# A change to a kernel

A Trainium2 kernel in raw Bass. Each change is traced through the code before it is run; then its result is given, and at the end why.

## The inputs

The reference program's inputs, by name, type and shape:

~~~text
x: float32 [50000, 128]
src: int32 [25000]
dst: int32 [25000]
edge_type_32: int32 [25000]
edge_weight: float32 [25000]
L0_gnn_Wk: float32 [128, 128]
L0_gnn_bk: float32 [128]
L0_gnn_Wq: float32 [128, 128]
L0_gnn_bq: float32 [128]
L0_gnn_Wv: float32 [128, 128]
L0_gnn_bv: float32 [128]
L0_gnn_rel_att: float32 [8, 16]
L0_gnn_rel_msg: float32 [8, 16, 16]
L1_gnn_w_loop: float32 [128, 128]
L1_gnn_w_bases: float32 [8, 128, 128]
L1_gnn_w_rel_coef: float32 [32, 8]
L1_gnn_att_l_w: float32 [1, 128]
L1_gnn_w_bias: float32 [128]
L1_gnn_bn_gamma: float32 [128]
L1_gnn_bn_beta: float32 [128]
~~~

## The kernel

This version passes the check below. Parts that the changes do not touch are left out, as marked.

~~~python
# ... lines 1 to 4 stand in the diff
ACT = mybir.ActivationFunctionType
AX = mybir.AxisListType
F32 = mybir.dt.float32
BF16 = mybir.dt.bfloat16
I32 = mybir.dt.int32
NODES = 50000
EDGES = 25000
D = 128
# ... lines 13 to 15 left out
BASES = 8
P = 128
T = -(-EDGES // P)
G = 4
NG = T // G
# ... lines 21 to 33 left out
XS = 3
LEAD = 3
XM = 4
CLEAR_FROM = 20
# ... lines 38 to 43 stand in the diff
DEEP = 8
FILL = 8
# ... lines 46 to 55 left out
class Turn:
    def __init__(self, i, k):
        self.i, self.k = i, k
        self.g = UNROLL * i + k
        self.starts = isinstance(i, int) and i == 0
        self.last = isinstance(i, int) and self.g == NG - 1
        self.np = LASTP if self.last else P
# ... lines 63 to 92 left out
class Chain:
    def __init__(self, eng, sem):
        self.eng, self.sem, self.n = eng, sem, 0
    def __call__(self, ins):
        self.n += 1
        ins.then_inc(self.sem, 1)
        self.eng.wait_ge(self.sem, self.n)
class LoopChain:
    def __init__(self, eng, sem, per, turn):
        self.eng, self.sem, self.per, self.turn, self.n = eng, sem, per, turn, 0
    def __call__(self, ins, wait=True):
        self.n += 1
        ins.then_inc(self.sem, 1)
        if wait:
            self.wait(self.n)
    def wait(self, n):
        self.eng.wait_ge(self.sem, self.turn * self.per + n)
    def end(self):
        assert self.n == self.per, (self.n, self.per)
def program(nc, x, src, dst, near, rel, ew, wk, wk_t, bk, wq_t, bq, wv, bv, rel_att, rel_msg, w_loop, w_bases,
# ... lines 113 to 118 left out
    def sb(name, shape, dt=F32, c=ctx):
        return c.enter_context(nc.sbuf_tensor(name, shape, dt))
    with ctx:
        rows = sb("rows", [P, T + 2, D])
# ... lines 123 to 142 left out
        valid = sb("valid", [P, T + 1])
# ... lines 144 to 156 left out
        scrap = sb("scrap", [P, 4])
        wq_sb = sb("wq_sb", [D, D])
        wkv_sb = sb("wkv_sb", [D, 2 * D])
        bq_parts = sb("bq_parts", [3, D], BF16)
        bkv_parts = sb("bkv_parts", [3, 2 * D], BF16)
# ... lines 162 to 164 left out
        base_att = sb("base_att", [D, BASES])
        coef_blocks = sb("coef_blocks", [P, G * BASES])
        vec_rows = sb("vec_rows", [3, 3, D])
        centre_row = sb("centre_row", [3, D])
# ... lines 169 to 192 stand in the diff
    def rows(a, b):
        for j in range(a, b):
            last = nc.vector.bn_stats(st[0:np, j, :], x[0:np, j, :])
        return last
    def combine():
        tt(p[:, 2, 0:n], s[:, :, 1], s[:, :, 4], ALU.add)
        tt(p[:, 1, 0:n], s[:, :, 2], s[:, :, 5], ALU.add)
        return tt(p[:, 0, 0:n], s[:, :, 1], s[:, :, 4], ALU.subtract)
# ... lines 201 to 206 left out
    (rows, combine, square), finish = row_stats_steps(nc, st, part, np, x, n)
# ... lines 208 to 211 left out
def split3(nc, m, link, out, x, t):
    f, b = t
    n = x.shape[-1]
    f, b, pick = f[:, 0:n], b[:, :, 0:n], m["ident"]
    cp, tt = nc.vector.tensor_copy, nc.vector.tensor_tensor
    link(cp(b[:, 0, :], x))
    link(tt(f, x, b[:, 0, :], ALU.subtract))
    link(cp(b[:, 1, :], f))
    link(tt(f, f, b[:, 1, :], ALU.subtract))
    link(cp(b[:, 2, :], f))
# ... lines 222 to 236 stand in the diff
            return new_sem(name)
        edge_i = sb("edge_i", [P, 3, T], I32)
        near_i = sb("near_i", [P, 2], I32)
        iota_i = sb("iota_i", [P, RELS], I32)
# ... lines 241 to 265 stand in the diff
            n_edges = 0
# ... lines 267 to 290 left out
            sp.dma_start(ends_all[:, :, :], ends_dram.partition_broadcast(P)).then_inc(s_ends_in, 16)
        @block.scalar
        def _(act):
            act.wait_ge(s_zero, 1)
            for h in range(HEADS):
                a, b = h * DK, (h + 1) * DK
                act.dma_start(msg_blocks[a:b, a:b], m["rel_msg"][h]).then_inc(s_blocks, 16)
# ... lines 298 to 301 left out
        def _(pool):
# ... lines 303 to 317 left out
            nc.gpsimd.affine_select(out=carried_by[:, :], in_=carried_by[:, :], compare_op=ALU.is_gt, fill=0.0,
                                    base=0, pattern=[[1, P]], channel_multiplier=-1).then_inc(s_pool_done, 1)
        @block.vector
        def _(dve):
            link = Chain(dve, s_dve)
            ts, tt, cp = nc.vector.tensor_scalar, nc.vector.tensor_tensor, nc.vector.tensor_copy
            dve.wait_ge(s_edges, 16 * 5)
            cp(dst_x[:, 1:T + 1], edge_i[:, 1, :])
            cp(dst_x[:, 0:1], near_i[:, 0:1])
            cp(dst_x[:, T + 1:T + 2], near_i[:, 1:2])
            cp(m["rel_f"][:, :], edge_i[:, 2, :])
            cp(gather_idx[:, :, 0:G], edge_i[:, 0, :].rearrange("p (g j) -> p g j", j=G))
            link(cp(ends[:, 0:1], edge_i[:, 1, 0:1]))
# ... lines 331 to 336 stand in the diff
            cp(more[:, 0:T - 1], equal[:, 1:T])
# ... lines 338 to 341 left out
            ts(m["pen_headed"][:, :], equal[:, 0:1], -1.0, NONE, ALU.add, ALU.mult)
            link(cp(m["more_c"][:, :], more[:, :]))
# ... lines 344 to 359 left out
            link(tt(pen_same[0][:, 0:T], t0[:, 0:T], head_end[:, :], ALU.mult))
            link(nc.vector.reduce_sum(valid[:, T:T + 1], pen_same[0][:, 0:T], AX.X))
            link(ts(t1[:, 0:T], t1[:, 0:T], -1.0, 1.0, ALU.mult, ALU.add))
            link(tt(valid[:, 0:T], t0[:, 0:T], t1[:, 0:T], ALU.mult))
            ts(t0[:, 0:T], dst_x[:, 1:T + 1], float(NODES), None, ALU.is_lt)
            link(ts(t0[:, T:T + 1], dst_x[:, 1:2], float(NODES), None, ALU.is_lt))
            link(tt(valid[:, :], valid[:, :], t0[:, :], ALU.mult))
            ts(t0[:, 0:T], dst_x[:, 1:T + 1], float(-NODES), None, ALU.add)
            link(ts(t0[:, T:T + 1], dst_x[:, 1:2], float(-NODES), None, ALU.add))
            link(tt(t0[:, :], t0[:, :], valid[:, :], ALU.mult))
# ... lines 370 to 375 stand in the diff
            link(tt(t1[:, 0:T], t1[:, 0:T], head_end[:, :], ALU.mult))
            link(nc.vector.reduce_sum(part[:, 0:1], t1[:, 0:T], AX.X))
            link(tt(part[:, 0:1], part[:, 0:1], part[:, 1:2], ALU.add))
            cp(m["head_idx"][:, :], part[:, 0:1])
            dve.wait_ge(s_ends_in, 16)
            flat = ends_all[:, :, :].rearrange("p q c -> p (q c)")
            for q, mine in enumerate((dst_x[:, 1:2], dst_x[:, T:T + 1])):
                ts(same[q][:, :], flat, mine, None, ALU.is_equal)
            link(ts(base_tmp[:, 0:P], ends_all[:, :, 0], dst_x[:, T:T + 1], None, ALU.is_equal))
# ... lines 385 to 401 stand in the diff
            pe.wait_ge(s_blocks, 16 * N_BLOCKS)
            pe.wait_ge(s_pool_done, 1)
            mm = nc.tensor.matmul
            mm(ps[:, 0, 0:D], m["ones_row"][:, :], att_row[:, :], start=True, stop=True)
            mm(ps[:, 1, 0:D], wv_nat[:, :], msg_blocks[:, :], start=True, stop=True)
            mm(ps[0:3, 2, 0:D], bv_col[:, :].to_broadcast([D, 3]), msg_blocks[:, :], start=True, stop=True)\
                .then_inc(s_mm, 1)
class Count:
    def __init__(self, eng, sem):
        self.eng, self.sem, self.n = eng, sem, 0
    def __call__(self, ins):
        self.n += 1
        ins.then_inc(self.sem, 1)
        return self.n
    def wait(self, n):
        self.eng.wait_ge(self.sem, n)
# ... lines 418 to 455 left out
def flow0(nc, m):
    rows, ident, att, coef = m["rows"], m["ident"], m["att"], m["coef"]
# ... lines 458 to 464 stand in the diff
            return new_sem(f"{name}_f")
        def sems(name, n=2):
            return [sem(f"{name}{k}_") for k in range(n)]
# ... lines 468 to 502 left out
        ps_s = c.enter_context(nc.psum_tensor("ps_s_f", [P, 512], F32))
# ... lines 504 to 508 left out
        q_done, q_used = sem("q_done"), sem("q_used")
        kv_done, v_copied, k_used = (sems(n, KV) for n in ("kv_done", "v_copied", "k_used"))
        t_full, t_free = sems("t_full"), sems("t_free")
        x_in, x_out = sems("x_in", XS), sems("x_out", XS)
        x_stats, x_sd_ready, x_scale, x_normed, s_dve, s_att, s_grown, s_exp, s_weights = (sem(n) for n in (
            "x_stats", "x_sd_ready", "x_scale", "x_normed", "dve", "att", "grown", "exp", "weights"))
        xd_in, kept = sems("xd_in", 4), sems("kept", 4)
        summed, kept_first, stats_ready, sd_ready, scale_ready, normed, hot_ready, small_full, small_read = (
            sem(n) for n in ("summed", "kept_first", "stats_ready", "sd_ready", "scale_ready", "normed", "hot_ready",
                             "small_full", "small_read"))
# ... lines 519 to 525 stand in the diff
            return table[d * CHUNK:d * CHUNK + x_part(d) * CH, :].rearrange("(p j) d -> p j d", j=CH)
        def turn_of(g):
# ... lines 528 to 533 stand in the diff
                    if u > 0:
                        pool.wait_ge(t_full[e], ends_before(i - 2, e) + 1)
# ... lines 536 to 545 left out
            def scatter(col):
# ... lines 547 to 550 left out
                ).then_inc(sent, 16)
# ... lines 552 to 565 left out
            pool.wait_ge(sent, 16 * (T + 1))
        @block.sync
        def _(sp):
            def load_x(d):
                if d >= XS:
                    sp.wait_ge(x_out[d % XS], 16 * (d // XS))
                sp.dma_start(xin[0:x_part(d), d % XS, :, :], x_chunk(m["x"], d)).then_inc(x_in[d % XS], 16)
# ... lines 573 to 577 left out
            def keep(g):
                sp.wait_ge(summed, G * (g + 1))
                sp.dma_start(m["sums_table"][:, 1 + G * g:1 + G * g + G, :], turn_of(g)).then_inc(kept[g % 4], 16)
            def save(g):
                sp.wait_ge(normed, g + 1)
# ... lines 583 to 588 stand in the diff
                sp.dma_start(x_chunk(m["delta_table"], d), rows[0:np, 0:1, :].to_broadcast([np, CH, D]))\
                    .then_inc(s_cleared, 16)
# ... lines 591 to 614 left out
            sp.dma_start(m["xd_kept"][1][:, T, :], rows[:, FIX, :]).then_inc(s_saved, 16)
            sp.wait_ge(s_saved, 16 * (NG + 1))
            sp.wait_ge(s_cleared, 16 * NG)
        @block.tensor
        def _(pe):
# ... lines 620 to 691 left out
            def gather_parts(n, h):
                pe.wait_ge(s_mine, n + 1)
                for k in range(h):
                    for q in range(2):
# ... lines 696 to 701 stand in the diff
                    turn_ends(i + 1)
                if i < NG:
# ... lines 704 to 715 left out
        def _(act):
# ... lines 717 to 750 left out
            def normalise(g, n):
                act.wait_ge(scale_ready, g + 1)
                if g < NG:
                    act.wait_ge(kept[g % 4], 16 * (g // 4 + 1))
                    if g < NG - 1:
                        act.wait_ge(summed, G * (g + 1) + 1)
# ... lines 757 to 814 left out
        def _(dve):
            tt, ts, stt, cp = (nc.vector.tensor_tensor, nc.vector.tensor_scalar, nc.vector.scalar_tensor_tensor,
# ... lines 817 to 824 left out
            def x_measure(d):
                s, np = d % XS, x_part(d)
                dve.wait_ge(x_in[s], 16 * (d // XS + 1))
# ... lines 828 to 909 left out
            def across_begin():
# ... lines 911 to 916 left out
                cp(mine[:, 0, 1, 0:HEADS], tops[:, s, :, PIECE_W[-1] - 1]).then_inc(s_mine, 1)
# ... lines 918 to 920 left out
                tt(part[:, :, :], mine[:, 0, :, 0:HEADS], whole[:, 0, :, 0:HEADS], ALU.subtract).then_inc(s_part, 1)
            def across_end():
# ... lines 923 to 930 left out
                cp(mine[:, 1, 1, HEADS:HEADS + 1], deg[:, T - 1:T]).then_inc(s_mine, 1)
# ... lines 932 to 964 left out
            def sum_step(k):
# ... lines 966 to 975 left out
                if t is not None and t > 0 and t in PIECE_FROM:
                    dve.wait_ge(summed, G * t)
# ... lines 978 to 980 left out
                if p is not None:
                    dve.wait_ge(summed, G * (p + 1))
# ... lines 983 to 989 left out
                for j in range(G):
                    if t is not None:
                        if j == 0:
                            mark.wait(weighed)
                        else:
                            dve.wait_ge(summed, G * t + j)
                        stt(row_at(rows, G * t + j), before, m["cont"][:, G * t + j:G * t + j + 1],
                            row_at(rows, G * t + j), ALU.mult, ALU.add).then_inc(summed, 1)
# ... lines 998 to 1005 left out
                if t is not None:
                    if t >= 2:
                        dve.wait_ge(t_full[1], hots_before(t - 2) + 1)
                    tt(hot[:, t % 2, :, :], m["iota_rel"][:, :].unsqueeze(1).to_broadcast([P, G, RELS]),
                       m["rel_f"][:, G * t:G * t + G].unsqueeze(2).to_broadcast([P, G, RELS]), ALU.is_equal)\
                        .then_inc(hot_ready, 1)
# ... lines 1012 to 1017 stand in the diff
                x_scales(d)
            for i in range(LAST_TURN):
# ... lines 1020 to 1037 left out
                if STEP_AT.get(i) == NG - 1:
                    dve.wait_ge(summed, G * NG)
                    cp(tail[:, :], rows[:, T, :]).then_inc(s_tail, 1)
                    dve.wait_ge(s_tail, 1)
                    tt(of_heads(tail[:, :]), of_heads(tail[:, :]),
                       part[:, 1, :].unsqueeze(2).to_broadcast([P, HEADS, DK]), ALU.mult).then_inc(s_scaled, 1)
            dve.wait_ge(s_head, 16)
            link(tt(of_heads(head[:, :]), of_heads(head[:, :]),
                    part[:, 0, :].unsqueeze(2).to_broadcast([P, HEADS, DK]), ALU.mult))
            dve.wait_ge(s_carried, 1)
            link(tt(rows[:, FIX, :], ps_qkv[:, 0, 0, :], head[:, :], ALU.add))
            mark.wait(residual(NG, rows[:, FIX:FIX + 1, :], 1))
            row_stats(nc, link, st[:, NG % 2, :, :], mv[:, NG % 2, :, :], P, z[:, NG % 4, :, :], 1)\
                .then_inc(stats_ready, 1)
# ... lines 1052 to 1064 stand in the diff
            return new_sem(f"{name}_g")
        def sems(name, n=2):
            return [sem(f"{name}{k}_") for k in range(n)]
        def ps(name, shape):
            return c.enter_context(nc.psum_tensor(f"{name}_g", shape, F32))
        ends = sb("gathered", [P, 4, G, D])
        ends_t = sb("gathered_t", [P, 2, G * P])
        bases_sb = sb("bases_sb", [D, BASES * D + BASES])
        by_t = sb("carried_by_t", [P, P])
        sel = sb("sel", [P, 2, G, BASES])
# ... lines 1075 to 1096 left out
        ps_xd, ps_dd, ps_g = ps_x[:, 0:D], ps_x[:, D:2 * D + 1], ps_x[:, 2 * D + 1:3 * D + 2]
        ps_o = ps_p[:, 1, 2, :]
        fetched, turned, turned_sb, score_done, begun, row_done = (
            sems("fetched", 4), *(sems(n) for n in ("turned", "turned_sb", "score_done", "begun", "row_done")))
        based = [sems(f"based{h}_") for h in range(3)]
        p_free = [sems(f"p_free{h}_") for h in range(3)]
        x_in, grammed = sems("x_in"), sems("grammed")
        xd_in, used, masked, kept = (sems(n, 4) for n in ("xd_in", "used", "masked", "kept"))
        s_bases, by_turned, by_sb, l_carried, s_dve, s_ones, summed, s_grown, s_exp, s_weights = (sem(n) for n in (
# ... lines 1106 to 1112 stand in the diff
            return ps_p[:, j % 2, b // 3, b % 3 * D:(b % 3 + 1) * D]
        def turn_of(g):
            return rows[:, 1 + G * g:1 + G * g + G, :]
# ... lines 1116 to 1119 left out
        @block.gpsimd
        def _(pool):
            def scatter(col):
                nc.gpsimd.indirect_dma_start(
                    out=m["delta_table"][:, :],
                    out_offset=bass.IndirectOffsetOnAxis(ap=scatter_idx[:, col:col + 1], axis=0),
                    in_=rows[:, 1 + col, :], in_offset=None, bounds_check=NODES - 1, oob_is_err=False,
                ).then_inc(sent, 16)
            def scatter_turns(i):
                for g in SUMS_AT.get(i, ()):
# ... lines 1130 to 1138 stand in the diff
                        in_offset=bass.IndirectOffsetOnAxis(ap=gather_idx[:, i, j:j + 1], axis=0),
                    ).then_inc(fetched[i % 4], 16)
# ... lines 1141 to 1151 left out
            pool.wait_ge(sent, 16 * (T + 1))
        @block.sync
        def _(sp):
            def load_x(d):
                if d >= 2:
                    sp.wait_ge(grammed[d % 2], d // 2)
                sp.dma_start(xg[0:x_part(d), d % 2, :, 0:D], m["x1_table"][d * CHUNK:d * CHUNK + x_part(d) * CH, :]
                             .rearrange("(p j) d -> p j d", j=CH)).then_inc(x_in[d % 2], 16)
            def load_end(g):
                if g >= 4:
                    sp.wait_ge(used[g % 4], g // 4)
                sp.dma_start(xd[:, g % 4, :, :], m["xd_kept"][1][:, G * g:G * g + G, :]).then_inc(xd_in[g % 4], 16)
# ... lines 1164 to 1171 stand in the diff
                for g in SUMS_AT.get(i, ()):
                    load_end(g)
# ... lines 1174 to 1177 left out
        @block.tensor
        def _(pe):
            mm = nc.tensor.matmul
            def turn_rows(i):
                pe.wait_ge(fetched[i % 4], 64 * (i // 4 + 1))
                if i > 0:
                    pe.wait_ge(turned_sb[(i - 1) % 2], (i - 1) // 2 + 1)
# ... lines 1185 to 1187 left out
            def by_bases(i, j):
                n = i * (G // 2) + j // 2
                if j == 0:
                    pe.wait_ge(turned_sb[i % 2], i // 2 + 1)
                for k in range(3):
                    if n > 0:
                        pe.wait_ge(p_free[k][j % 2], n)
                    elif j == 1 and k == 2:
                        pe.wait_ge(s_dve, CARRIED)
# ... lines 1197 to 1201 left out
            def gram(i, j):
                s, np = i % 2, x_part(i)
                if j == 0:
                    pe.wait_ge(x_in[s], 16 * (i // 2 + 1))
# ... lines 1206 to 1209 left out
            def products(g, n=G):
# ... lines 1211 to 1213 left out
                for j in range(n):
                    add(ps_xd, xd[:, s4, j, :], delta[:, s4, j, 0:D])
                    last = add(ps_dd, delta[:, s4, j, 0:D], delta[:, s4, j, :])
                last.then_inc(used[s4], 1)
            def zeros(start):
                out = ps_x[:, 0:3 * D + 2]
                return mm(out, ident[:, :], rows[:, 0, 0:1].to_broadcast([P, 3 * D + 2]), start=start,
                          stop=not start, skip_group_check=True)
            def gather_parts(n):
                pe.wait_ge(s_mine, n + 1)
                for q in range(2):
# ... lines 1225 to 1230 stand in the diff
            mm(ps_o[:, P:P + BASES], by_t[:, :], m["logits_fix"][:, :], start=True, stop=True)\
                .then_inc(l_carried, 1)
# ... lines 1233 to 1255 left out
            zeros(False).then_inc(s_stats, 1)
        @block.scalar
        def _(act):
            def turned_out(i):
# ... lines 1260 to 1262 left out
                nc.scalar.activation(ends_t[:, i % 2, :], ps_t[:, :], ACT.Copy).then_inc(turned_sb[i % 2], 1)
# ... lines 1264 to 1271 left out
            def mask(g, j):
                s4, t = g % 4, G * g + j
                if j == 0:
                    if g >= 4:
                        act.wait_ge(used[s4], g // 4)
                    act.wait_ge(summed, G * (g + 1))
                nc.scalar.activation(delta[:, s4, j, 0:D], rows[:, 1 + t, :], ACT.Copy, scale=m["valid"][:, t:t + 1])
                if j == G - 1:
                    nc.scalar.activation(delta[:, s4, :, D], m["valid"][:, G * g:G * g + G], ACT.Copy)\
# ... lines 1281 to 1283 left out
            def grown_exp(n):
# ... lines 1285 to 1290 stand in the diff
                share = len(work) // G
# ... lines 1292 to 1307 left out
        def _(dve):
            tt, ts, stt, cp = (nc.vector.tensor_tensor, nc.vector.tensor_scalar, nc.vector.scalar_tensor_tensor,
# ... lines 1310 to 1313 left out
            def opening():
                dve.wait_ge(by_turned, 1)
                cp(by_t[:, :], ps_o[:, 0:P]).then_inc(by_sb, 1)
# ... lines 1317 to 1372 left out
            def across():
# ... lines 1374 to 1376 left out
                cp(mine[:, 0, 1:2], tops[:, s, w - 1:w]).then_inc(s_mine, 1)
                boundary(0, m["pen_same"], ALU.max, ALU.add)
                tt(part[:, :], mine[:, 0, :], whole[:, 0, :], ALU.subtract).then_inc(s_part, 1)
            def across_end():
# ... lines 1381 to 1385 left out
                cp(mine[:, 1, 1:2], own[:, 1:2]).then_inc(s_mine, 1)
# ... lines 1387 to 1395 left out
            def chain(g, j, weighed):
                t = G * g + j
                if t > 0:
                    dve.wait_ge(summed, t)
# ... lines 1400 to 1403 left out
                stt(rows[:, 1 + t, :], rows[:, t, :], by, rows[:, 1 + t, :], ALU.mult, ALU.add).then_inc(summed, 1)
# ... lines 1405 to 1408 left out
            def join(i, j):
                dve.wait_ge(p_free[2][j % 2], i * (G // 2) + j // 2 + 1)
                tt(rows[:, 1 + G * i + j, :], even[:, j % 2, :], odd[:, j % 2, :], ALU.add).then_inc(row_done[j % 2], 1)
# ... lines 1412 to 1419 left out
            def body(i):
# ... lines 1421 to 1426 left out
                for j in range(G):
# ... lines 1428 to 1450 left out
                    logits_at[i] = mark(tt(sel[:, s, j, :], ps_p[:, j % 2, 2, 2 * D:2 * D + BASES], dst_logits[:, t, :],
# ... lines 1452 to 1455 left out
                        score_of(i - 1, picked)
# ... lines 1457 to 1466 stand in the diff
            weights_end(NC - 2)
# ... lines 1468 to 1476 left out
            dve.wait_ge(summed, T)
            ts(tail[:, :], rows[:, T, :], part[:, 1:2], None, ALU.mult).then_inc(s_scaled, 1)
# ... lines 1479 to 1481 left out
            tt(rows[:, FIX, :], ps_t[:, 3 * P:4 * P], head[:, :], ALU.add).then_inc(s_fix, 1)
            dve.wait_ge(used[fix4], NG // 4)
            dve.wait_ge(s_fix, 1)
            cp(delta[:, fix4, 0, D:D + 1], m["valid"][:, T:T + 1])
            ts(delta[:, fix4, 0, 0:D], rows[:, FIX, :], m["valid"][:, T:T + 1], None, ALU.mult)\
                .then_inc(masked[fix4], 1)
            dve.wait_ge(s_stats, 1)
            cp(m["gram_sb"][:, :], ps_g[:, 0:D + 1])
            cp(m["xd_sb"][:, :], ps_xd)
# ... lines 1491 to 1497 stand in the diff
            return new_sem(f"{name}_c")
# ... lines 1499 to 1507 left out
        mu = sb("mu", [3, D])
        ps_rows = c.enter_context(nc.psum_tensor("ps_rows_c", [P, 512], F32))
        ps_outer = c.enter_context(nc.psum_tensor("ps_outer_c", [P, 2, 512], F32))
        ps_cw = c.enter_context(nc.psum_tensor("ps_cw_c", [P, 512], F32))
# ... lines 1512 to 1522 stand in the diff
            ts(cross[:, :], m["xd_sb"][:, :], 1.0 / NODES, None, ALU.mult)
            link(stt(own[:, :], m["dd_sb"][:, 0:D], 1.0 / NODES, m["ident"][:, :], ALU.mult, ALU.mult))
# ... lines 1525 to 1528 left out
            link(tt(mu[:, :], ps_rows[0:3, D:2 * D], m["vec_rows"][:, 0, :], ALU.add))
            link(tt(mu[:, :], mu[:, :], d_row[:, :], ALU.add))
            link(tt(m["centre_row"][:, :], m["vec_rows"][:, 0, :], mu[:, :], ALU.subtract))
            dve.wait_ge(s_outer, 1)
            tt(cov[:, :], gram_n[:, :], ps_outer[:, 0, 0:D], ALU.subtract).then_inc(s_cov, 1)
            link(tt(cross[:, :], cross[:, :], ps_outer[:, 1, 0:D], ALU.subtract))
            dve.wait_ge(s_cw, 1)
            link(stt(cw[:, :], cross[:, :], 2.0, ps_cw[:, 0:D], ALU.mult, ALU.add))
            link(tt(cw[:, :], cw[:, :], m["wloop_sb"][:, :], ALU.mult))
            tt(cw[:, :], cw[:, :], own[:, :], ALU.add).then_inc(s_cw_sb, 1)
            link(tt(mu[:, :], d_row[:, :], d_row[:, :], ALU.mult))
            dve.wait_ge(s_var, 1)
            tt(m["var_row"][:, :], ps_var[0:3, 0:D], mu[:, :], ALU.subtract)
# ... lines 1542 to 1547 stand in the diff
            mm(ps_rows[0:3, 2 * D:3 * D], mean_d[:, :].to_broadcast([D, 3]), m["ident"][:, :], start=True, stop=True)\
                .then_inc(s_row, 1)
# ... lines 1550 to 1555 left out
            mm(ps_var[0:3, 0:D], m["ones_col"][:, :].to_broadcast([P, 3]), cw[:, :], start=True, stop=True)\
                .then_inc(s_var, 1)
def output_stats_steps(nc, st, part, diff, var, x, n):
    tt, stt = nc.vector.tensor_tensor, nc.vector.scalar_tensor_tensor
    halves = st.rearrange("p n (h k) -> p n k h", h=2)
    def rows(a, b):
# ... lines 1562 to 1564 left out
    def sums():
        return nc.vector.tensor_reduce(part[:, 0:2, :].rearrange("p k n -> p n k"), halves[:, :, 1:3, :], AX.X, ALU.add)
# ... lines 1567 to 1572 left out
        return tt(var, diff, part[:, 1, :], ALU.add)
    return rows, sums, differences, square, finish
# ... lines 1575 to 1581 stand in the diff
            return [new_sem(f"{name}_o{k}") for k in range(n)]
        def ps(name, shape):
            return c.enter_context(nc.psum_tensor(f"{name}_o", shape, F32))
        def space(n, slots):
            return rows[:, 4 * CH * n:(4 * n + slots) * CH, :].rearrange("p (s j) d -> p s j d", s=slots)
        x1, delta, z, y = space(0, DEEP), space(2, DEEP), space(4, 4), space(5, 4)
        split_f = sb("split_f", [3, 2 * D])
        split_b = sb("split_b", [3, 3, 2 * D], BF16)
# ... lines 1590 to 1602 left out
        ps_t = ps("ps_t", [P, 2, G * P])
        ps_u = ps("ps_u", [P, 2, CH, D])
        ps_a = ps("ps_a", [P, 512])
        ps_m = ps("ps_m", [P, 512])
        mv = ps_m[:, 0:4 * CH * 3].rearrange("p (s k j) -> p s k j", s=4, k=3)
        turned, turned_sb, lin = (sems(n) for n in ("turned", "turned_sb", "lin"))
        x_in, x_used, d_in, d_scaled = (sems(n, DEEP) for n in ("x_in", "x_used", "d_in", "d_scaled"))
        zed, sd_ready, scale_ready, normed, x_out = (
# ... lines 1611 to 1617 stand in the diff
            def load(t):
# ... lines 1619 to 1621 left out
                sp.dma_start(x1[0:t.np, s8, :, :], m["x1_table"][ds(t.g * CHUNK, t.np * CH), :]
                             .rearrange("(p j) d -> p j d", j=CH)).then_inc(x_in[s8], 16)
                if u8 > 0:
# ... lines 1625 to 1630 stand in the diff
            mm = nc.tensor.matmul
            def turn_rows(t):
                s, s8 = t.slot(), t.g % DEEP
                pe.wait_ge(x_in[s8], 16 * (t.g // DEEP + 1))
                for h in range(2):
                    pe.wait_ge(turned_sb[h], t.g)
# ... lines 1637 to 1639 left out
            def body(t):
# ... lines 1641 to 1645 left out
                for h in range(2):
                    pe.wait_ge(turned_sb[h], t.g + 1)
# ... lines 1648 to 1660 left out
        def _(act):
            def turned_out(t):
                s, u = t.slot(), t.uses()
                act.wait_ge(lin[s], u)
                for h in range(2):
                    act.wait_ge(turned[h], t.g + 1)
                    nc.scalar.activation(x1_t[:, s, h * G * P:(h + 1) * G * P], ps_t[:, h, :], ACT.Copy)\
                        .then_inc(turned_sb[h], 1)
# ... lines 1669 to 1686 left out
            def step(t, p, pp):
# ... lines 1688 to 1690 left out
                    normalise(pp, 0, CH // 2)
                if p:
# ... lines 1693 to 1698 stand in the diff
            each_turn(lambda t: step(t, t.prev(), t.prev() and t.prev().prev()))
            step(None, LAST, LAST.prev())
# ... lines 1701 to 1703 left out
        @block.vector
        def _(dve):
            link = Chain(dve, s_rows)
            ts, tt, stt = nc.vector.tensor_scalar, nc.vector.tensor_tensor, nc.vector.scalar_tensor_tensor
            ts(r[:, 0, :], m["var_row"][:, :], EPS, None, ALU.add).then_inc(s_sqrt, 1)
# ... lines 1709 to 1776 left out
        @block.gpsimd
        def _(pool):
            def scale(t):
                s8, u8 = t.g % DEEP, t.g // DEEP
                pool.wait_ge(d_in[s8], 16 * (u8 + 1))
                for j in range(0, CH, 2):
# ... lines 1783 to 1788 stand in the diff
    import numpy as np
    import concourse.bacc as bacc
    from concourse.bass_utils import run_bass_kernel_spmd as run
# ... lines 1792 to 1813 left out
~~~

## The check

Each version is built for the chip and then run in the instruction-level simulator with its race detector on. The run must end, and the outputs must be finite and agree with the reference within bounds. A version can fail by a data race, a semaphore race, a deadlock, NaN or inf, wrong values, a read of memory that it has not written, or a refusal by the build. The simulator fills memory that was never written with NaN and refuses most reads of bytes that still belong to an earlier tile.

## Change 1, to the kernel above

~~~diff
--- before.py
+++ after.py
@@ -1,4 +1,4 @@
-from contextlib import ExitStack, contextmanager
+from contextlib import ExitStack
 import concourse.bass as bass
 from concourse import mybir
 ALU = mybir.AluOpType
@@ -38,6 +38,7 @@
 FIRST_STEP = 24
 CARRIED = 2
 BEHIND = 5
+RENEW_AT = 14
 STEP_EVERY = 2
 EARLY_STEPS = (NG - FIRST_STEP) // STEP_EVERY + 1
 DRAIN = 4
@@ -169,24 +170,28 @@
         var_row = sb("var_row", [3, D])
         logits_fix = sb("logits_fix", [P, BASES])
         dst_logits = sb("dst_logits", [P, T, BASES])
-        m = dict(locals())
-        setup(nc, m)
-        flow0(nc, m)
-        m["gram_sb"] = sb("gram_sb", [P, D + 1])
-        m["xd_sb"] = sb("xd_sb", [D, D])
-        m["dd_sb"] = sb("dd_sb", [D, D + 1])
-        flow1(nc, m)
-        centre(nc, m)
-        output(nc, m)
-@contextmanager
-def phase_sems(nc):
-    made = []
-    def sem(name):
-        made.append(nc.alloc_semaphore(name))
-        return made[-1]
-    yield sem
-    nc.clear_and_free_semaphores(made)
-    nc.all_engine_barrier()
+        first_sems, later_sems = Semaphores(nc), Semaphores(nc)
+        with nc.Block() as block:
+            m = dict(locals())
+            with ExitStack() as c:
+                setup(nc, m, c)
+                flow0(nc, m)
+            m["gram_sb"] = sb("gram_sb", [P, D + 1])
+            m["xd_sb"] = sb("xd_sb", [D, D])
+            m["dd_sb"] = sb("dd_sb", [D, D + 1])
+            flow1(nc, m)
+            centre(nc, m)
+            output(nc, m)
+        later_sems.clear()
+        nc.all_engine_barrier()
+class Semaphores:
+    def __init__(self, nc):
+        self.nc, self.made = nc, []
+    def __call__(self, name):
+        self.made.append(self.nc.alloc_semaphore(name))
+        return self.made[-1]
+    def clear(self):
+        self.nc.clear_and_free_semaphores(self.made)
 def row_stats_steps(nc, st, part, np, x, n):
     s, p = st[0:np, 0:n, :], part[0:np]
     tt = nc.vector.tensor_tensor
@@ -222,15 +227,15 @@
     link(nc.vector.tensor_scalar(out, b[:, 0, :], pick[0:3, 0:1], None, ALU.mult))
     for k in (1, 2):
         link(nc.vector.scalar_tensor_tensor(out, b[:, k, :], pick[0:3, k:k + 1], out, ALU.mult, ALU.add))
-def setup(nc, m):
+def setup(nc, m, c):
     (dst_x, cont, more, pen_cont, pen_more, stops, in_first, in_last, inside, pen_first, pen_last, head_end, valid,
      apart, same, pen_same, ident) = (m[n] for n in (
         "dst_x", "cont", "more", "pen_cont", "pen_more", "stops", "in_first", "in_last", "inside", "pen_first",
         "pen_last", "head_end", "valid", "apart", "same", "pen_same", "ident"))
     gather_idx, scatter_idx, carried_by, rows = m["gather_idx"], m["scatter_idx"], m["carried_by"], m["rows"]
     ends_dram = nc.dram_tensor("ends_dram", [P, 2], F32).ap()
-    with ExitStack() as c:
-        new_sem = c.enter_context(phase_sems(nc))
+    with ExitStack() as only_here:
+        new_sem = m["first_sems"]
         def sb(name, shape, dt=F32):
             return c.enter_context(nc.sbuf_tensor(name, shape, dt))
         def sem(name):
@@ -241,25 +246,25 @@
         step_i = sb("step_i", [P, T], I32)
         part_i = sb("part_i", [P, 1], I32)
         part = sb("part", [P, 2])
-        bases = sb("bases", [D, BASES * D])
-        split_f = sb("split_f", [3, 2 * D])
+        bases = rows[:, T - 12:T - 4, :].rearrange("p t d -> p (t d)")
+        split_f = rows[0:3, T - 24:T - 22, :].rearrange("p t d -> p (t d)")
         split_b = sb("split_b", [3, 3, 2 * D], BF16)
-        equal = sb("equal", [P, T + 1])
-        t0 = sb("t0", [P, T + 1])
-        t1 = sb("t1", [P, T + 1])
+        equal, t0, t1 = (rows[:, T - a:T - a + 2, :].rearrange("p t d -> p (t d)")[:, 0:T + 1] for a in (30, 28, 26))
         ends = sb("ends", [P, 2])
-        ends_all = sb("ends_all", [P, P, 2])
-        wv_nat = sb("wv_nat", [D, D])
-        msg_blocks = sb("msg_blocks", [D, D])
-        bias3 = sb("bias3", [3, 3, D])
+        ends_all = rows[:, T - 22:T - 20, :].rearrange("p t d -> p (t d)").rearrange("p (q c) -> p q c", c=2)
+        wv_nat, msg_blocks = rows[:, T - 31, :], rows[:, T - 32, :]
+        bias3 = rows[0:3, T - 35:T - 32, :]
         bv_col = sb("bv_col", [D, 1])
         att_row = sb("att_row", [1, D])
-        base_tmp = sb("base_tmp", [D, BASES * D])
-        ps = c.enter_context(nc.psum_tensor("ps_setup", [P, 3, 512], F32))
+        base_tmp = rows[:, T - 20:T - 12, :].rearrange("p t d -> p (t d)")
+        att_all = rows[:, T - 36, :]
+        ps = only_here.enter_context(nc.psum_tensor("ps_setup", [P, 3, 512], F32))
         s_zero, s_blocks, s_edges, s_weights = sem("s_zero"), sem("s_blocks"), sem("s_edges"), sem("s_weights")
         s_pool, s_pool_done, s_dve, s_mm = (sem(n) for n in ("s_pool", "s_pool_done", "s_dve", "s_mm"))
         s_ends, s_ends_out, s_ends_in = (sem(n) for n in ("s_ends", "s_ends_out", "s_ends_in"))
-        block = c.enter_context(nc.Block())
+        s_setup = m["s_setup"] = sem("s_setup")
+        m["s_pool_done"] = s_pool_done
+        block = m["block"]
         N_BLOCKS = HEADS + G
         @block.sync
         def _(sp):
@@ -331,6 +336,7 @@
             cp(ends[:, 1:2], edge_i[:, 1, T - 1:T]).then_inc(s_ends, 1)
             link(ts(t0[:, 0:T], dst_x[:, 1:T + 1], float(NODES - 1), None, ALU.min))
             link(cp(gather_idx[:, :, G:2 * G], t0[:, 0:T].rearrange("p (g j) -> p g j", j=G)))
+            m["index_ready"] = s_dve, link.n
             link(tt(equal[:, :], dst_x[:, 0:T + 1], dst_x[:, 1:T + 2], ALU.is_equal))
             nc.vector.memset(cont[:, 0:1], 0.0)
             cp(cont[:, 1:T], equal[:, 1:T])
@@ -370,6 +376,14 @@
             link(ts(t0[:, :], t0[:, :], float(NODES), None, ALU.add))
             link(cp(scatter_idx[:, 0:T + 1], t0[:, :]))
             dve.wait_ge(s_pool_done, 1)
+            dve.wait_ge(s_mm, 1)
+            cp(att_all[:, :], ps[:, 0, 0:D])
+            cp(m["wkv_sb"][:, D:2 * D], ps[:, 1, 0:D])
+            link(cp(bias3[:, 1, :], ps[0:3, 2, 0:D]))
+            t = (split_f, split_b)
+            split3(nc, m, link, m["bkv_parts"][:, :], bias3[:, 0:2, :].rearrange("p a d -> p (a d)"), t)
+            split3(nc, m, link, m["bq_parts"][:, :], bias3[:, 2, :], t)
+            m["parts_ready"] = s_dve, link.n
             cp(m["iota_rel"][:, :], iota_i[:, :])
             cp(part[:, 1:2], part_i[:, :])
             link(cp(t1[:, 0:T], step_i[:, :]))
@@ -385,17 +399,11 @@
             link(tt(carried_by[:, :], carried_by[:, :], base_tmp[:, 0:P], ALU.mult))
             for q in range(2):
                 ts(pen_same[q][:, :], same[q][:, :], -1.0, FAR, ALU.add, ALU.mult)
-            dve.wait_ge(s_mm, 1)
             link(tt(base_tmp[:, :].rearrange("i (b o) -> i b o", b=BASES),
                     bases[:, :].rearrange("i (b o) -> i b o", b=BASES),
-                    ps[:, 0, 0:D].unsqueeze(1).to_broadcast([D, BASES, D]), ALU.mult))
+                    att_all[:, :].unsqueeze(1).to_broadcast([D, BASES, D]), ALU.mult))
             nc.vector.tensor_reduce(m["base_att"][:, :], base_tmp[:, :].rearrange("i (b o) -> i b o", b=BASES),
-                                    AX.X, ALU.add)
-            cp(m["wkv_sb"][:, D:2 * D], ps[:, 1, 0:D])
-            link(cp(bias3[:, 1, :], ps[0:3, 2, 0:D]))
-            t = (split_f, split_b)
-            split3(nc, m, link, m["bkv_parts"][:, :], bias3[:, 0:2, :].rearrange("p a d -> p (a d)"), t)
-            split3(nc, m, link, m["bq_parts"][:, :], bias3[:, 2, :], t)
+                                    AX.X, ALU.add).then_inc(s_setup, 1)
         @block.tensor
         def _(pe):
             pe.wait_ge(s_weights, 16 * 13)
@@ -458,7 +466,7 @@
     gather_idx, scatter_idx = m["gather_idx"], m["scatter_idx"]
     scale = float(DK) ** -0.5
     with ExitStack() as c:
-        new_sem = c.enter_context(phase_sems(nc))
+        new_sem = m["first_sems"]
         def sb(name, shape, dt=F32):
             return c.enter_context(nc.sbuf_tensor(f"{name}_f", shape, dt))
         def sem(name):
@@ -519,7 +527,9 @@
         s_mine, s_all, s_part, s_part_exp, s_deg, s_tail, s_scaled, s_carried, s_head, s_saved, sent, s_cleared = (
             sem(n) for n in ("mine", "all", "part", "part_exp", "deg", "tail", "scaled", "carried", "head",
                              "row_saved", "sent", "cleared"))
-        block = c.enter_context(nc.Block())
+        s_fix0 = sem("fix0")
+        m["layer0_sems"] = sent, s_saved, s_cleared, s_fix0
+        block = m["block"]
         def x_part(d):
             return LASTP if d == NG - 1 else P
         def x_chunk(table, d):
@@ -528,6 +538,8 @@
             return rows[:, 1 + G * g:1 + G * g + G, :]
         @block.gpsimd
         def _(pool):
+            s_index, index_ready = m["index_ready"]
+            pool.wait_ge(s_index, index_ready)
             for i in range(NG):
                 s, u = i % 2, i // 2
                 for e, landed in enumerate((src_in, dst_in)):
@@ -583,6 +595,7 @@
                 sp.dma_start(m["xd_kept"][1][:, G * g:G * g + G, :], turn_of(g)).then_inc(s_saved, 16)
             for d in range(XS):
                 load_x(d)
+            sp.wait_ge(m["s_pool_done"], 1)
             sp.dma_start(m["sums_table"][:, 0, :], rows[:, 0, :]).then_inc(kept_first, 16)
             def clear(d):
                 np = x_part(d)
@@ -696,6 +709,8 @@
                         last = nc.tensor.transpose(ps_qkv[:, k, q, :], mine[:, n, q, k:k + 1].to_broadcast([P, P]),
                                                    ident[:, :])
                 last.then_inc(s_all, 1)
+            s_parts, parts_ready = m["parts_ready"]
+            pe.wait_ge(s_parts, parts_ready)
             turn_ends(0)
             for i in range(LAST_TURN + 1):
                 if i + 1 < NG:
@@ -1012,6 +1027,7 @@
                 if p is not None:
                     mark.wait(step_done)
                     finish().then_inc(stats_ready, 1)
+            dve.wait_ge(m["s_setup"], 1)
             degree_begin()
             for d in range(LEAD):
                 x_measure(d)
@@ -1052,13 +1068,13 @@
             mark.wait(scale_of(NG, 1))
             shift_of(NG, 1)
             dve.wait_ge(small_full, SMALL_STEPS + 1)
-            ts(m["logits_fix"][:, :], ps_s[:, 0:BASES], m["valid"][:, T:T + 1], None, ALU.mult)
+            ts(m["logits_fix"][:, :], ps_s[:, 0:BASES], m["valid"][:, T:T + 1], None, ALU.mult).then_inc(s_fix0, 1)
 def flow1(nc, m):
     rows, ident, coef = m["rows"], m["ident"], m["coef"]
     gather_idx, scatter_idx, dst_logits = m["gather_idx"], m["scatter_idx"], m["dst_logits"]
     score, weight = m["att"][:, 0, :], m["att"][:, 1, :]
     with ExitStack() as c:
-        new_sem = c.enter_context(phase_sems(nc))
+        new_sem = m["later_sems"]
         def sb(name, shape, dt=F32):
             return c.enter_context(nc.sbuf_tensor(f"{name}_g", shape, dt))
         def sem(name):
@@ -1106,7 +1122,10 @@
             "bases", "by_turned", "by_sb", "l_carried", "dve", "ones", "summed", "grown", "exp", "weights"))
         s_mine, s_all, s_part, s_part_exp, s_scaled, s_carried, s_head, s_fix, s_stats, sent = (sem(n) for n in (
             "mine", "all", "part", "part_exp", "scaled", "carried", "head", "fix", "stats", "sent"))
-        block = c.enter_context(nc.Block())
+        renewed = m["renewed"] = sem("renewed")
+        m["layer1_sems"] = sent, s_stats
+        sent0, saved0, cleared0, s_fix0 = m["layer0_sems"]
+        block = m["block"]
         fix4 = NG % 4
         part_of = [0, 3 * D, 6 * D, BASES * D + BASES]
         def product(j, b):
@@ -1130,9 +1149,17 @@
                     pool.wait_ge(summed, G * (g + 1))
                     for j in range(G):
                         scatter(G * g + j)
+            pool.wait_ge(s_fix0, 1)
+            pool.wait_ge(cleared0, 16 * NG)
             for i in range(NG):
                 if i >= 4:
                     pool.wait_ge(turned[i % 2], i // 2 - 1)
+                if i == RENEW_AT:
+                    pool.wait_ge(turned_sb[0], 1)
+                    pool.wait_ge(summed, 1)
+                    pool.wait_ge(x_in[0], 16)
+                    m["first_sems"].clear()
+                    nc.gpsimd.memset(m["scrap"][:, :], 0.0).then_inc(renewed, 1)
                 for j in range(G):
                     nc.gpsimd.indirect_dma_start(
                         out=ends[:, i % 4, j, :], out_offset=None, in_=m["x1_table"][:, :],
@@ -1164,8 +1191,10 @@
             def keep(g):
                 sp.wait_ge(summed, G * (g + 1))
                 sp.dma_start(m["sums_table"][:, 1 + G * g:1 + G * g + G, :], turn_of(g)).then_inc(kept[g % 4], 16)
+            sp.wait_ge(s_fix0, 1)
             sp.dma_start(bases_sb[:, 0:BASES * D].rearrange("i (b o) -> i b o", b=BASES),
                          m["w_bases"].rearrange("b i o -> i b o")).then_inc(s_bases, 16)
+            sp.wait_ge(sent0, 16 * (T + 1))
             for i in range(NG + 3):
                 if i < NG:
                     load_x(i)
@@ -1225,6 +1254,7 @@
                     last = nc.tensor.transpose(ps_t[:, q * P:(q + 1) * P], mine[:, n, q:q + 1].to_broadcast([P, P]),
                                                ident[:, :])
                 last.then_inc(s_all, 1)
+            pe.wait_ge(s_fix0, 1)
             nc.tensor.transpose(ps_o[:, 0:P], m["carried_by"][:, :], ident[:, :]).then_inc(by_turned, 1)
             zeros(True)
             pe.wait_ge(by_sb, 1)
@@ -1285,6 +1315,7 @@
                 act.wait_ge(s_grown, n + 1)
                 nc.scalar.activation(grown[:, 0:PIECE_W[n] + 1], grown[:, 0:PIECE_W[n] + 1], ACT.Exp)\
                     .then_inc(s_exp, 1)
+            act.wait_ge(s_fix0, 1)
             turned_out(0)
             for i in range(NG):
                 work = masks(i - 1)
@@ -1457,10 +1488,13 @@
                     if j == 1 and i in PIECE_ENDS:
                         weights_begin(PIECE_ENDS.index(i))
             logits_at = {}
+            dve.wait_ge(s_fix0, 1)
             cp(bases_sb[:, BASES * D:BASES * D + BASES], m["base_att"][:, :])
             nc.vector.memset(xg[:, 0, :, D:D + 1], 1.0)
             nc.vector.memset(xg[:, 1, :, D:D + 1], 1.0).then_inc(s_ones, 1)
             opening()
+            dve.wait_ge(sent0, 16 * (T + 1))
+            dve.wait_ge(saved0, 16 * (NG + 1))
             for i in range(NG):
                 body(i)
             join(NG - 1, G - 1)
@@ -1491,7 +1525,7 @@
             cp(m["dd_sb"][:, :], ps_dd)
 def centre(nc, m):
     with ExitStack() as c:
-        new_sem = c.enter_context(phase_sems(nc))
+        new_sem = m["later_sems"]
         def sb(name, shape, dt=F32):
             return c.enter_context(nc.sbuf_tensor(f"{name}_c", shape, dt))
         def sem(name):
@@ -1512,11 +1546,12 @@
         ps_var = c.enter_context(nc.psum_tensor("ps_var_c", [P, 512], F32))
         s_dve, s_mean, s_row, s_row_sb, s_outer, s_cov, s_cw, s_cw_sb, s_var = (sem(n) for n in (
             "s_dve", "s_mean", "s_row", "s_row_sb", "s_outer", "s_cov", "s_cw", "s_cw_sb", "s_var"))
-        block = c.enter_context(nc.Block())
+        block = m["block"]
         @block.vector
         def _(dve):
             link = Chain(dve, s_dve)
             ts, tt, stt = nc.vector.tensor_scalar, nc.vector.tensor_tensor, nc.vector.scalar_tensor_tensor
+            dve.wait_ge(m["renewed"], 1)
             ts(mean_d[:, :], m["dd_sb"][:, D:D + 1], 1.0 / NODES, None, ALU.mult)
             ts(mean_x[:, :], m["gram_sb"][:, D:D + 1], 1.0 / NODES, None, ALU.mult).then_inc(s_mean, 1)
             ts(gram_n[:, :], m["gram_sb"][:, 0:D], 1.0 / NODES, None, ALU.mult)
@@ -1542,6 +1577,7 @@
         @block.tensor
         def _(pe):
             mm = nc.tensor.matmul
+            pe.wait_ge(m["renewed"], 1)
             pe.wait_ge(s_mean, 1)
             nc.tensor.transpose(ps_rows[0:1, 0:D], mean_x[:, :], m["ident"][:, :])
             mm(ps_rows[0:3, D:2 * D], mean_x[:, :].to_broadcast([D, 3]), m["wloop_sb"][:, :], start=True, stop=True)
@@ -1575,7 +1611,7 @@
 def output(nc, m):
     rows, ident = m["rows"], m["ident"]
     with ExitStack() as c:
-        new_sem = c.enter_context(phase_sems(nc))
+        new_sem = m["later_sems"]
         def sb(name, shape, dt=F32):
             return c.enter_context(nc.sbuf_tensor(f"{name}_o", shape, dt))
         def sems(name, n=2):
@@ -1611,7 +1647,8 @@
             sems(n, 4) for n in ("zed", "sd_ready", "scale_ready", "normed", "x_out"))
         s_add, s_relu, s_stat, s_rstd, s_rows, s_sqrt, s_sqrt_done, s_a, s_bc, s_ready, s_tail = (
             sems(n, 1)[0] for n in ("add", "relu", "stat", "rstd", "rows", "sqrt", "sqrt_done", "a", "bc", "ready", "tail"))
-        block = c.enter_context(nc.Block())
+        sent1, s_stats1 = m["layer1_sems"]
+        block = m["block"]
         STATS = 4
         @block.sync
         def _(sp):
@@ -1625,6 +1662,9 @@
                     sp.wait_ge(s_add, 2 * (t.g - DEEP + 1))
                 sp.dma_start(delta[0:t.np, s8, :, :], m["delta_table"][ds(t.g * CHUNK, t.np * CH), :]
                              .rearrange("(p j) d -> p j d", j=CH)).then_inc(d_in[s8], 16)
+            sp.wait_ge(m["renewed"], 1)
+            sp.wait_ge(s_stats1, 1)
+            sp.wait_ge(sent1, 16 * (T + 1))
             each_turn(load)
         @block.tensor
         def _(pe):
@@ -1693,6 +1733,7 @@
                     deviation(p)
                 if pp:
                     normalise(pp, CH // 2, CH)
+            act.wait_ge(m["renewed"], 1)
             act.wait_ge(s_sqrt, 1)
             nc.scalar.activation(r[:, 1, :], r[:, 0, :], ACT.Sqrt).then_inc(s_sqrt_done, 1)
             turned_out(Turn(0, 0))
@@ -1783,6 +1824,7 @@
                     last = nc.gpsimd.tensor_tensor(delta[:, s8, j:j + 2, :], delta[:, s8, j:j + 2, :],
                                                    a_all[:, :].unsqueeze(1).to_broadcast([P, 2, D]), ALU.mult)
                 last.then_inc(d_scaled[s8], 1)
+            pool.wait_ge(m["renewed"], 1)
             pool.wait_ge(s_ready, 1)
             each_turn(scale)
 def kernel(**inputs):
~~~

### Trace

1. The hunks in order.
 - Constants: `RENEW_AT = 14`.
 - `program`: the phases share one `nc.Block()`. `first_sems` serves setup and flow0, `later_sems` the rest. The block exit and barrier after each phase go.
 - Setup: temporaries move into `rows` columns T-36 to T-4. `ps_setup` closes when setup ends. `s_setup` is new.
 - Setup, DVE: `index_ready` and `parts_ready` are recorded. The PSUM reads and `split3` calls move earlier, and `att_all` holds bank 0's product.
 - flow0: waits on `index_ready`, `s_pool_done`, `parts_ready` and `s_setup`, and a final increment `s_fix0`.
 - flow1: `s_fix0` gates, waits on `sent0`, `saved0` and `cleared0`, a clear of the first semaphores at turn 14, then `renewed`.
 - centre: DVE and PE wait for `renewed`.
 - output: SP, ACT and Pool wait for `renewed`. SP also waits for `s_stats1` and `sent1`.

2. Do the moved setup buffers overlap? T = 196 and `rows` has 198 columns. `att_all` is 160, `bias3` 161-163, `msg_blocks` 164, `wv_nat` 165, `equal` 166-167, `t0` 168-169, `t1` 170-171, `split_f` 172-173, `ends_all` 174-175, `base_tmp` 176-183, `bases` 184-191. All are disjoint. `equal` needs 197 of 256 elements and `ends_all` needs exactly 256. DVE enters flow0 through `dve.wait_ge(m["s_setup"], 1)`, on the last reduction of setup.

3. Is the earlier `split3` fed? DVE waits `s_pool_done` for `ident`, then `s_mm`. PE gives `s_mm` after `pe.wait_ge(s_weights, 16 * 13)` and the block waits. `bias3[:, 1, :]` is copied under `link`. The reads of `ps` all precede `parts_ready`, and PE waits for that before `turn_ends(0)`, so PE cannot overwrite `ps_setup` early. The `wkv_sb` copy is older than the same count. This place holds.

4. Can flow0's Pool gather with unfinished indices? `gather_idx[:, :, 0:G]` is copied before the linked copy of `gather_idx[:, :, G:2 * G]`, whose count is `index_ready`. The Trainium skill (VectorE, ScalarE and GpSimdE queues) calls these strict FIFO, and the later completion stands behind both copies. SP's read of `rows[:, 0, :]` gets `s_pool_done`.

5. Does the clear at i = 14 come after each engine's last wait on a first semaphore? Pool waits `turned[0] >= 14 // 2 - 1 = 6`, so PE is past its `s_fix0` wait. `turned_sb[0] >= 1` puts ACT past its own. `summed >= 1` puts DVE past `sent0` and `saved0`. `x_in[0] >= 16` puts SP past `sent0`. Pool's own waits are earlier in its stream. Centre and output may get the freed numbers. DVE and PE wait for `renewed` in centre, the other three in output.

6. Can `summed >= 1` arrive before gather 14? Turns 0 to 13 are fetched without it. Which turn runs `chain(0, 0)` depends on the piece constants and on `body`, which are left out. The printed lines show no cycle. Whether `scrap` has another user in flow1 is also left out.

7. Is DRAM ordered? flow1's Pool waits `cleared0 >= 16 * 49 = 784` before anything scatters into `delta_table`. flow0's Pool ended on `sent >= 16 * 197`, before flow1 gathers from `x1_table`, and SP repeats that with `sent0`. Output's loads wait for `sent1 >= 3152`. Whether the last `x_out` transfers finish before `s_fix0` is in omitted lines.

8. Does output's PE overwrite PSUM that centre still reads? Centre has `ps_rows` in one bank, `ps_outer` in two, then `ps_cw` and `ps_var`. If the addresses restart, `ps_t` covers banks 0-1 and `ps_u` banks 2-5, so `ps_var` lies under `ps_u`. PE passed `s_cw_sb` before its last centre matmul, after the printed DVE reads of `ps_outer` and `ps_cw`. `ps_u` is written behind `pe.wait_ge(turned_sb[h], t.g + 1)`. ACT raises that only after `s_sqrt`, which DVE raises after it has issued its `ps_var` read. No fault here.

9. What replaced the barrier between flow1 and centre on DVE itself? The last DVE lines of flow1 are:
 - `cp(m["gram_sb"][:, :], ps_g[:, 0:D + 1])`
 - `cp(m["xd_sb"][:, :], ps_xd)`
 - `cp(m["dd_sb"][:, :], ps_dd)`
 None has a `then_inc`. The next DVE lines are `dve.wait_ge(m["renewed"], 1)` and `ts(mean_d[:, :], m["dd_sb"][:, D:D + 1], ...)`. Does `renewed` order them? Pool raises it once, at turn 14 of 49, on facts from early flow1. DVE's tail needs all 49 turns, so the value is already 1 and the wait passes at once. It says nothing about the copy of `dd_sb`.

10. Does queue order alone save that read? The Trainium skill (VectorE, the DRAIN section) says the DRAIN does not make a same-engine read-after-write safe, and that a semaphore, or one instruction between, removes the measured stale read. Between `cp(dd_sb)` and `ts(mean_d)` there is no DVE instruction, only a sequencer wait. `dd_sb` is [128, 129] and the reader takes column 128, the last one written: the tail case that page reports stale. The kernel's own idiom is to put `link` or a waited semaphore on each dependent pair, as with `s_tail` and `s_fix`.

11. Other pairs of the same kind. `ts(mean_x, m["gram_sb"][:, D:D + 1])` reads `gram_sb` with no completion wait since its copy, and so do `gram_n` and `cross` for `gram_sb` and `xd_sb`. At the next seam, centre ends with `tt(m["var_row"][:, :], ps_var[0:3, 0:D], mu[:, :], ALU.subtract)`, which raises nothing. Output's DVE starts with `link = Chain(dve, s_rows)`, which emits nothing by itself, then `ts(r[:, 0, :], m["var_row"][:, :], EPS, ...)`. The former block exit and `all_engine_barrier` stood there; now no wait of any kind does.

12. Were the other seams covered? Setup to flow0 has `s_setup` and flow0 to flow1 has `s_fix0`, both waited on by DVE itself. Flow1 to centre and centre to output have no counterpart, so the omission is confined to two seams.

13. Weighing. The unordered write and read of `dd_sb` and `gram_sb` occurs on every schedule, and the `var_row` pair follows later. The possible hang at turn 14 and a late `x_out` cannot be established from the printed lines. The forecast is a report from the race detector at the seam from flow1 to centre: DVE reads `dd_sb` with nothing ordering it after its own copy. The residual doubt is whether re-entering the engine's section of the shared block adds an ordering of its own.

Verdict before the run: it fails with a data race (chance of passing: 24 in 100).

### Result

The version failed with a data race.

~~~text
RaceCondition: Single-core race (core 0)
READ(dd_sb) without proper synchronization with prior op WRITE(dd_sb) which is DVE instruction #4768, but this READ is only synchronized with DVE instructions through #4765.
Prior Instruction I-21611 : DVE TensorCopy out=[dt.float32@dd_sb_set:[[129, 128], [1, 129]]] in=[dt.float32@ps_x_g_set+128:[[512, 128], [1, 129]]] 
Current Instruction I-21615 : DVE TensorScalarPtr wait:S[renewed_g]>=1 out=[dt.float32@mean_d_c_set:[[1, 128], [1, 1]]] in=[dt.float32@dd_sb_set+128:[[129, 128], [1, 1]], 0.00002] op0=AluOpType.mult reverse0=False op1=AluOpType.bypass reverse1=False apply_transpose=False is_tensor_scalar_addr=False is_scalar_tensor_tensor=False is_tensor_tensor_scan=False negate_second_output=False 
~~~

## Trying a fix

Step 9 found this fault: `WRITE(dd_sb)` is DVE #4768, I-21611, while the `mean_d` read, I-21615, waits only on `renewed_g` and is synchronized through #4765. The repair counts that last copy on `s_fix`, covering `gram_sb` and `xd_sb` too, and links step 11's `var_row` write.

~~~diff
--- before.py
+++ after.py
@@ -1523,5 +1523,6 @@
             cp(m["gram_sb"][:, :], ps_g[:, 0:D + 1])
             cp(m["xd_sb"][:, :], ps_xd)
-            cp(m["dd_sb"][:, :], ps_dd)
+            cp(m["dd_sb"][:, :], ps_dd).then_inc(s_fix, 1)
+            dve.wait_ge(s_fix, 2)
 def centre(nc, m):
     with ExitStack() as c:
@@ -1574,5 +1575,5 @@
             link(tt(mu[:, :], d_row[:, :], d_row[:, :], ALU.mult))
             dve.wait_ge(s_var, 1)
-            tt(m["var_row"][:, :], ps_var[0:3, 0:D], mu[:, :], ALU.subtract)
+            link(tt(m["var_row"][:, :], ps_var[0:3, 0:D], mu[:, :], ALU.subtract))
         @block.tensor
         def _(pe):
~~~

DVE now waits for the completion of its last flow1 copy, with the two older copies completing before it, and for `var_row` before output reads it. The count of 2 rests on `s_fix` standing at exactly 1, as the printed lines show. The main risk is a second race hidden behind the first, in centre or output, where left-out buffers reuse flow1's memory. The printed waits cover those seen. Chance of passing: 77 in 100.

The patched version passed the check.

The run confirms that both edits together pass the simulator's check; the patched version was not run on a chip. The patch cures the fault by adding completion waits on DVE's own writes, and the shared block and the late clear stay. The `link` on `var_row` was not tested alone, so its need is not proven by a run. The wait for the first pair could also stand at the start of centre, before `mean_d`, with the increment kept on the copy of `dd_sb`.

## Why change 1 failed

The rule is that a same-engine read-after-write on DVE, with no explicit drain or barrier between, needs a completion wait. The race detector enforces it, and the Trainium skill (VectorE, DRAIN section) says that the DRAIN does not make a same-engine read-after-write safe. In the kernel before the change each phase had its own `nc.Block()`, and `phase_sems` ended it with `nc.clear_and_free_semaphores(made)` and `nc.all_engine_barrier()`, which protected these lines. The chip may be exposed too: the stale tail reported there is of a bf16 tile, and this tile is fp32.

The trace in hindsight. The forecast was right. Steps 9 and 10 decided it and hold. Steps 6 and 7 left doubts on omitted lines, and step 8 rested on assumed PSUM addresses and on centre PE lines that are left out. The patched version's pass shows no hang at turn 14 and no reported fault from late `x_out` transfers in the simulator. The failing run's message settles the doubt in step 13: re-entering the block section gave this read no ordering after the copy. The `var_row` pair of step 11 was not reached by the failing run; the patched version closes it with `link`.

To carry over. When phases with separate blocks and barriers are merged into one block, check at each seam every access of the old phase against each access of the next phase to the same bytes, where either one writes, and in PSUM also any two engines' accesses to the same bank and quadrant, reads included. That holds between engines, and also on one engine such as DVE, where a read of its own earlier write needs a completion wait or an explicit drain. A wait on a semaphore that was raised without regard to the earlier access, as `renewed` was, does not cover the pair.
